# A change to a kernel

A Trainium2 kernel in Tile for eight cores. Each change is traced through the code before it is run; then its result is given, and at the end why.

## The inputs

From the reference program:

~~~python
kernel_name = 'mk_macaron_d1_jaxref_r8_b293f8'
~~~

The reference program's inputs, by name, type and shape, before any split over the cores:

~~~text
L0_attn_x: bfloat16 [2, 2048, 128]
L0_attn_rope_cos: bfloat16 [508, 4]
L0_attn_rope_sin: bfloat16 [508, 4]
L0_attn_wq: bfloat16 [128, 128]
L0_attn_wk: bfloat16 [128, 128]
L0_attn_wv: bfloat16 [128, 128]
L0_attn_wo: bfloat16 [128, 128]
L0_attn_q_norm_w: bfloat16 [8]
L0_attn_k_norm_w: bfloat16 [8]
L0_ffn_gate_w: bfloat16 [8, 128]
L0_ffn_w_gate: bfloat16 [8, 128, 176]
L0_ffn_w_up: bfloat16 [8, 128, 176]
L0_ffn_w_down: bfloat16 [8, 176, 128]
L0_ffn_sw_gate: bfloat16 [128, 176]
L0_ffn_sw_up: bfloat16 [128, 176]
L0_ffn_sw_down: bfloat16 [176, 128]
L0_ffn_shared_gate_w: bfloat16 [1, 128]
~~~

## The kernel

This version passes the check below. Parts that the changes do not touch are left out, as marked.

~~~python
import math
import numpy as np
import ml_dtypes
import concourse.tile as tile
import concourse.bass as bass
from concourse import mybir
A = mybir.ActivationFunctionType
O = mybir.AluOpType
AX = mybir.AxisListType
BF = mybir.dt.bfloat16
F16 = mybir.dt.float16
F32 = mybir.dt.float32
I32 = mybir.dt.int32
GROUPS = [list(range(8))]
NCH = 13
SHIFT = 50.0
BG = 1.8
def input_shard_spec():
    return {}
def _selector():
    s = np.zeros((9, NCH * 128), np.float32)
    for i in range(1584):
        s[i // 176, i] = 1.0
    return s.astype(ml_dtypes.bfloat16)
def _rope_pad():
    t = np.zeros((64, 8), np.float32)
    t[:, 0:4] = 1.0
    return t.astype(ml_dtypes.bfloat16)
class Kern:
    def __init__(self, tc, ins, outs, cp, wp, pp):
        self.tc, self.nc, self.ins, self.out = tc, tc.nc, ins, outs[0]
        self.cp, self.wp, self.pp = cp, wp, pp
    def ps(self, tag, shape, dt, name):
        return self.pp.tile(shape, dt, name=name, tag=tag, bufs=3 if tag == "S" else 1)
    def identity(self):
        nc, cp = self.nc, self.cp
        ones = self.ones = cp.tile([128, 128], F32, name="ones")
        nc.gpsimd.memset(ones[:], 1.0)
        self.mhalf = cp.tile([128, 64], F32, name="mhalf")
        nc.gpsimd.memset(self.mhalf[:], -0.5)
        warm = cp.tile([128, 1], F32, name="warm")
        nc.scalar.activation(warm[:], ones[:, 0:1], A.Silu)
        self.id32 = cp.tile([128, 128], F32, name="id32")
        nc.gpsimd.affine_select(out=self.id32[:], in_=ones[:], compare_op=O.is_equal, fill=0.0, base=0,
                                pattern=[[-1, 128]], channel_multiplier=1)
        self.id16 = cp.tile([128, 128], F16, name="id16")
        nc.gpsimd.tensor_copy(self.id16[:], self.id32[:])
        self.idb = cp.tile([128, 128], BF, name="idb")
        nc.gpsimd.tensor_copy(self.idb[:], self.id32[:])
    def consts(self):
        nc, cp, ins = self.nc, self.cp, self.ins
# ... lines 52 to 54 left out
        warm = self.pewarm = cp.tile([128, 512], BF, name="pe_warm")
        nc.vector.memset(warm[:], 0.0)
        pw = self.ps("S", [128, 2, 512], F32, "pe_warm_out")
        for _ in range(16):
            nc.tensor.matmul(pw[:, 0, :], warm[:, 0:128], warm[:], start=True, stop=True)
        pid = nc.sync.partition_id()
        for h in range(2):
            xb = cp.tile([128, 2, 128], BF, name=f"xb{h}")
# ... lines 63 to 67 left out
        gw = self.gw = cp.tile([9, 128], BF, name="gw")
        nc.scalar.dma_start(out=gw[0:8, :], in_=ins["L0_ffn_gate_w"][:, :])
        nc.scalar.dma_start(out=gw[8:9, :], in_=ins["L0_ffn_shared_gate_w"][:, :])
        self.wg = cp.tile([128, NCH * 128], BF, name="wg")
        self.wu = cp.tile([128, NCH * 128], BF, name="wu")
# ... lines 73 to 76 left out
        self.sel = cp.tile([128, NCH * 128], BF, name="sel")
# ... lines 78 to 80 left out
        self.wd = cp.tile([128, NCH, 128], BF, name="wd")
# ... lines 82 to 84 left out
        wraw = self.wraw = cp.tile([128, 4, 128], BF, name="wraw")
        for i, n in enumerate(("wq", "wk", "wv", "wo")):
            (nc.sync if i % 2 else nc.scalar).dma_start(out=wraw[:, i, :], in_=ins["L0_attn_" + n][:, :])
        nw = cp.tile([128, 2, 8], BF, name="nw")
        for i, n in enumerate(("q_norm_w", "k_norm_w")):
            nc.gpsimd.dma_start(out=nw[:, i, :], in_=ins["L0_attn_" + n][:].unsqueeze(0).broadcast_to([128, 8]))
        dram = self.nc.dram_tensor("rope_tab", [512, 8], BF)
# ... lines 92 to 96 left out
        rb = cp.tile([128, 8], BF, name="rb")
        nc.gpsimd.dma_start(out=rb[0:64, :], in_=padt[:, :])
        nc.gpsimd.dma_start(out=rb[64:128, :], in_=dram[bass.ds(pidg * 64, 64), :])
        self.cos = cp.tile([128, 8], F32, name="cos")
        self.sin = cp.tile([128, 8], F32, name="sin")
# ... lines 102 to 107 left out
        self.wqk = cp.tile([128, 2, 16, 8], F32, name="wqk")
        nc.gpsimd.tensor_scalar(self.wqk[:, 0], nw[:, 0:1, :].broadcast_to([128, 16, 8]), 1.0 / math.sqrt(8.0), None, op0=O.mult)
        nc.gpsimd.tensor_copy(self.wqk[:, 1], nw[:, 1:2, :].broadcast_to([128, 16, 8]))
        self.wcos = cp.tile([128, 2, 16, 8], F32, name="wcos")
        self.wsin = cp.tile([128, 2, 16, 8], F32, name="wsin")
# ... lines 113 to 117 left out
        for h in range(2):
            q = cp.tile([128, 2, 4, 4, 32], F16, name=f"qtok{h}")
            k = cp.tile([128, 2, 2, 4, 32], F16, name=f"ktok{h}")
            v = cp.tile([128, 2, 16, 9], F16, name=f"vown{h}")
# ... lines 122 to 128 left out
            self.kown.append(cp.tile([128, 2, 256], F16, name=f"kown{h}"))
            self.kall.append(cp.tile([128, 8, 2, 256], F16, name=f"kall{h}"))
            self.vall.append(cp.tile([128, 8, 2 * 16 * 9], F16, name=f"vall{h}"))
        self.cTs = [cp.tile([128, 256], F16, name=f"cT{i}") for i in range(2)]
        self.qz = [cp.tile([128, 4, 4, 64], F16, name=f"qz{i}") for i in range(2)]
# ... lines 134 to 137 left out
        self.gwT = None
    def prep_gate(self):
        nc, cp, gw = self.nc, self.cp, self.gw
        pt = self.ps("pv", [128, 9], BF, "pt_gw")
        nc.tensor.transpose(pt[:], gw[:], self.idb[0:9, 0:9])
        self.gwT = cp.tile([128, 9], BF, name="gwT")
        nc.vector.tensor_copy(self.gwT[:, 0:8], pt[:, 0:8])
        nc.vector.tensor_scalar(self.gwT[:, 8:9], pt[:, 8:9], 0.5, None, op0=O.mult)
    def prep_weights(self):
        nc, cp, wraw = self.nc, self.cp, self.wraw
        pw = self.ps("pv", [128, 4, 128], BF, "pt_w")
        for i in range(4):
            nc.tensor.transpose(pw[:, i, :], wraw[:, i, :], self.idb[:])
        self.wqkvo = cp.tile([128, 512], BF, name="wqkvo")
        nc.vector.tensor_copy(self.wqkvo[:], pw[:].rearrange("p a b -> p (a b)"))
    def rsqrt(self, x, scale, eps, n, pre, power=False, pool=True):
        nc, wp = self.nc, self.wp
        v = wp.tile([128, n], F32, name=pre + "_rv", tag=f"rs_v{n}", bufs=2)
        nc.vector.tensor_scalar(v[:], x, scale, eps, op0=O.mult, op1=O.add)
        y = wp.tile([128, n], F32, name=pre + "_rs", tag=f"rs_y{n}", bufs=2)
# ... lines 158 to 160 left out
        sh = wp.tile([128, n], I32, name=pre + "_sh", tag=f"rs_sh{n}", bufs=2)
        nc.vector.tensor_scalar(sh[:], v[:].bitcast(I32), 1, None, op0=O.logical_shift_right)
        nc.vector.tensor_scalar(y[:].bitcast(I32), sh[:], -1.0, float(0x5F3759DF), op0=O.mult, op1=O.add)
        t = wp.tile([128, n], F32, name=pre + "_t", tag=f"rs_t{n}", bufs=2)
# ... lines 165 to 172 left out
        for _ in range(2):
# ... lines 174 to 177 left out
    def ln_steps(self, x, pre, split, res):
        nc, wp = self.nc, self.wp
        g = nc.gpsimd
        st = wp.tile([128, 2, 6], F32, name=pre + "_st", tag="ln_st", bufs=2)
        mv = wp.tile([128, 2, 2], F32, name=pre + "_mv", tag="ln_mv", bufs=2)
# ... lines 183 to 189 left out
        hi = wp.tile([128, 2, 128], F16, name=pre + "_hi", tag="ln_hi", bufs=2)
# ... lines 191 to 196 left out
        xn = wp.tile([128, 2, 128], F32, name=pre + "_xn", tag="ln_xn", bufs=2)
# ... lines 198 to 201 left out
        lo = wp.tile([128, 2, 128], F16, name=pre + "_lo", tag="ln_lo", bufs=2)
# ... lines 203 to 205 left out
    def gating(self, lg, pre, bg, tag="m"):
        nc, wp = self.nc, self.wp
        e = nc.gpsimd if bg else nc.vector
        t8 = wp.tile([128, 2, 8], F32, name=pre + "_t8", tag="f_t8", bufs=2)
        for j in range(2):
            nc.vector.max(t8[:, j, :], lg[:, j, 0:8])
        yield 0.2
        nb = wp.tile([128, 2], F32, name=pre + "_nb", tag="f_nb", bufs=2)
        e.tensor_tensor(nb[:], t8[:, :, 0], t8[:, :, 1], op=O.add)
        e.tensor_scalar(nb[:], nb[:], -0.5, None, op0=O.mult)
        e.memset(t8[:, :, 2:8], 3.0e38)
        yield 0.3, 0.8
        rp = wp.tile([128, 2, 8], F32, name=pre + "_rp", tag="f_rp", bufs=2)
        for j in range(2):
            nc.vector.match_replace(rp[:, j, :], t8[:, j, :], lg[:, j, 0:8], -3.0e38)
        mk = wp.tile([128, 2, 9], F32, name=pre + "_mk", tag="f_mk", bufs=2)
        e.memset(mk[:], 1.0)
        nc.vector.tensor_tensor(mk[:, :, 0:8], rp[:], lg[:, :, 0:8], op=O.not_equal)
        th = wp.tile([128, 2, 9], F32, name=pre + "_th", tag="f_th", bufs=2)
        for j in range(2):
            nc.scalar.activation(th[:, j, 0:8], lg[:, j, 0:8], A.Tanh, bias=nb[:, j:j + 1], scale=1.0)
        nc.scalar.activation(th[:, :, 8], lg[:, :, 8], A.Tanh)
        yield 0.4, 1.0
        c = wp.tile([128, 2, 9], F16, name=pre + "_c", tag="f_c", bufs=2)
        nc.vector.scalar_tensor_tensor(c[:], th[:], 1.0, mk[:], op0=O.add, op1=O.mult)
        yield 0.2, 0.4
        pc = self.ps(tag, [9, 256], F16, pre + "_pc")
        for j in range(2):
            nc.tensor.transpose(pc[:, j * 128:(j + 1) * 128], c[:, j, :], self.id16[:])
        self.cT = self.cTs[self.nc_ % 2]
        self.nc_ += 1
        nc.vector.tensor_copy(self.cT[0:9, :], pc[:])
        yield 0.6
    def spread(self, cT, pre):
        nc = self.nc
        d = nc.dram_tensor(pre + "_cd", [9, 256], F16)
        nc.sync.dma_start(out=d[:, :], in_=cT[0:9, :])
        cb = self.cp.tile([128, NCH, 256], F16, name=pre + "_cb")
        for e in range(9):
            a, end = 176 * e, 176 * e + 176
            while a < end:
                n = min(end, (a // 128 + 1) * 128) - a
                nc.sync.dma_start(out=cb[a % 128:a % 128 + n, a // 128, :], in_=d[e:e + 1, :].broadcast_to([n, 256]))
                a += n
        return cb
    def ffn_bg(self, x, y, pre):
        bg = True
        nc, wp = self.nc, self.wp
        res = []
        yield from self.ln_steps(x, pre, True, res)
        hi, lo = res[0]
        pt = self.ps("m", [128, 4, 128], F16, pre + "_pt")
        for j in range(2):
            nc.tensor.transpose(pt[:, j, :], hi[:, j, :], self.id16[:])
        xT = wp.tile([128, 4, 128], F16, name=pre + "_xT", tag="f_xT", bufs=2)
        for j in range(2):
            nc.tensor.transpose(pt[:, 2 + j, :], lo[:, j, :], self.id16[:])
        nc.vector.tensor_copy(xT[:], pt[:])
        xhT = xT[:, 0:2, :].rearrange("p a b -> p (a b)")
        yield 0.6, 0.3
        pl = self.ps("m", [128, 2, 16], F32, pre + "_pl")
        for j in range(2):
            nc.tensor.matmul(pl[:, j, 0:9], xT[:, j, :], self.gwT[:], start=True, stop=False)
            nc.tensor.matmul(pl[:, j, 0:9], xT[:, 2 + j, :], self.gwT[:], start=False, stop=True)
        lg = wp.tile([128, 2, 9], F32, name=pre + "_lg", tag="f_lg", bufs=2)
        nc.vector.tensor_copy(lg[:], pl[:, :, 0:9])
        yield 0.6, 0.2
        yield from self.gating(lg, pre, bg)
        cT = self.cT
        hh = wp.tile([128, NCH, 256], F16, name=pre + "_h", tag="f_h", bufs=2)
        cb = self.spread(cT, pre)
        for c0 in range(0, NCH, 2):
            n = min(2, NCH - c0)
            rows = 128 if n == 2 else 48
            def mm(w, rhs, name):
                if self.tail:
                    p = self.ps("S", [128, 2, 512], F32, f"{pre}_{name}{c0}")[:, 0, :]
                    for i in range(n):
                        cc = c0 + i
                        nc.tensor.matmul(p[0:rows, i * 256:(i + 1) * 256], w[:, cc * 128:cc * 128 + rows], rhs, start=True, stop=True)
                    return p[0:rows, 0:n * 256]
                p = self.ps("m", [128, 512], F32, f"{pre}_{name}{c0}")
                self.cols += 512
                for i in range(n):
                    cc = c0 + i
                    nc.tensor.matmul(p[0:rows, i * 256:(i + 1) * 256], w[:, cc * 128:cc * 128 + rows], rhs, start=True, stop=True)
                return p[0:rows, 0:n * 256]
            def tl(name):
                return wp.tile([128, 512], F16, name=f"{pre}_{name}{c0}", tag="f_" + name, bufs=2)[0:rows, 0:n * 256]
            hv = hh[0:rows, c0:c0 + n, :].rearrange("p a b -> p (a b)")
            sg = tl("sgb")
            G = mm(self.wg, xhT, "g")
            if self.tail:
                nc.scalar.activation(sg, G, A.Silu)
                yield 0
                U = mm(self.wu, xhT, "u")
# ... lines 302 to 305 left out
            def act(th=th, sg=sg, G=G):
                nc.scalar.activation(th, G, A.Tanh, scale=0.5)
                nc.vector.scalar_tensor_tensor(sg, th, 1.0, G, op0=O.add, op1=O.mult)
            self.deferred.append(act)
            yield 9.0, 1.0
            U = mm(self.wu, xhT, "u")
            nc.vector.scalar_tensor_tensor(hv, U, 0.5, sg, op0=O.mult, op1=O.mult)
            yield 9.0
        for c0 in range(0, NCH, 4):
            m = min(4, NCH - c0)
            rows = 128 if m == 4 else 48
            hv = hh[0:rows, c0:c0 + m, :]
            nc.vector.tensor_tensor(hv, hv, cb[0:rows, c0:c0 + m, :], op=O.mult)
            yield 0.3
        po = self.ps("pv" if self.tail else "m", [128, 2, 128], F32, pre + "_po")
        self.hold = True
        for j in range(2):
            for cc in range(NCH):
                rows = 128 if cc < 12 else 48
                nc.tensor.matmul(po[:, j, :], hh[0:rows, cc, j * 128:(j + 1) * 128], self.wd[0:rows, cc, :], start=(cc == 0), stop=(cc == NCH - 1))
                if cc in (6, 12) and (cc, j) != (12, 1):
                    yield 0.6
        nc.vector.scalar_tensor_tensor(y, po[:], 0.25, x[:], op0=O.mult, op1=O.add)
        self.hold = False
        yield 0.4
    def ffn_fg(self, x, y, pre, power=True, late=False):
        nc, wp, V = self.nc, self.wp, self.nc.vector
        st = wp.tile([128, 2, 6], F32, name=pre + "_st", tag="ln_st", bufs=2)
        mv = wp.tile([128, 2, 2], F32, name=pre + "_mv", tag="ln_mv", bufs=2)
# ... lines 335 to 339 left out
        yield
        if self.gwT is None:
            self.prep_gate()
        hi = wp.tile([128, 2, 128], F16, name=pre + "_hi", tag="ln_hi", bufs=2)
        for j in range(2):
            V.tensor_scalar(hi[:, j, :], x[:, j, :], mv[:, j, 0:1], rs[:, j:j + 1], op0=O.subtract, op1=O.mult)
        yield
        pt = self.ps("S" if late else "m", [128, 4, 128], F16, pre + "_pt")
        xT = wp.tile([128, 4, 128], F16, name=pre + "_xT", tag="f_xT", bufs=2)
        for j in range(2):
            nc.tensor.transpose(pt[:, j, :], hi[:, j, :], self.id16[:])
        V.tensor_copy(xT[:, 0:2], pt[:, 0:2])
        xhT = xT[:, 0:2, :].rearrange("p a b -> p (a b)")
        hh = wp.tile([128, NCH, 256], F16, name=pre + "_h", tag="f_h", bufs=2)
        G, S, C = {}, {}, {}
        def span(p):
            n = 2 if p < 6 else 1
            return 2 * p, n, 128 if n == 2 else 48
        def issue(p):
            c0, n, rows = span(p)
            gu = G[p] = self.ps("S", [128, 2, 512], F32, f"{pre}_gu{p}")
            for a, w in ((0, self.wg), (1, self.wu)):
                for i in range(n):
                    cc = c0 + i
                    nc.tensor.matmul(gu[0:rows, a, i * 256:(i + 1) * 256], w[:, cc * 128:cc * 128 + rows], xhT, start=True, stop=True)
            S[p] = wp.tile([128, 512], F16, name=f"{pre}_sg{p}", tag="f_sgl" if late else "f_sg", bufs=7 if late else 4)
            nc.scalar.activation(S[p][0:rows, 0:n * 256], gu[0:rows, 0, 0:n * 256], A.Silu)
        def mult(p):
            c0, n, rows = span(p)
            hv = hh[0:rows, c0:c0 + n, :].rearrange("p a b -> p (a b)")
            V.tensor_tensor(hv, G[p][0:rows, 1, 0:n * 256], S[p][0:rows, 0:n * 256], op=O.mult)
        def spread(c0):
            m = min(4, NCH - c0)
            rows = 128 if m == 4 else 48
            cs = wp.tile([128, 4, 256], F16, name=f"{pre}_cs{c0}", tag="f_cs", bufs=2)
            CB = self.ps("S", [128, 2, 512], F32, f"{pre}_cb{c0}")
            cv = CB[:].rearrange("p a b -> p (a b)")
            for i in range(m):
                cc = c0 + i
                nc.tensor.matmul(cv[0:rows, i * 256:(i + 1) * 256], self.sel[:, cc * 128:cc * 128 + rows], self.cT[:], start=True, stop=True)
            C[c0] = cs[0:rows, 0:m].rearrange("p a b -> p (a b)")
            nc.scalar.copy(C[c0], cv[0:rows, 0:m * 256])
        def weigh(c0):
            m = min(4, NCH - c0)
            rows = 128 if m == 4 else 48
            hv = hh[0:rows, c0:c0 + m, :].rearrange("p a b -> p (a b)")
            V.tensor_tensor(hv, hv, C[c0], op=O.mult)
        def down(c0):
            for j in range(2):
                for cc in range(c0, min(c0 + 4, NCH)):
                    rows = 128 if cc < 12 else 48
                    nc.tensor.matmul(po[j][:, 0:128], hh[0:rows, cc, j * 128:(j + 1) * 128], self.wd[0:rows, cc, :], start=(cc == 0), stop=(cc == NCH - 1))
        def low():
            xn = wp.tile([128, 2, 128], F32, name=pre + "_xn", tag="ln_xn", bufs=2)
            for j in range(2):
                V.tensor_scalar(xn[:, j, :], x[:, j, :], mv[:, j, 0:1], rs[:, j:j + 1], op0=O.subtract, op1=O.mult)
            lo = wp.tile([128, 2, 128], F16, name=pre + "_lo", tag="ln_lo", bufs=2)
            V.tensor_tensor(lo[:], xn[:], hi[:], op=O.subtract)
            return lo
        def logits(lo, pt, tag="m"):
            for j in range(2):
                nc.tensor.transpose(pt[:, 2 + j, :], lo[:, j, :], self.id16[:])
            V.tensor_copy(xT[:, 2:4], pt[:, 2:4])
            pl = self.ps(tag, [128, 2, 16], F32, pre + "_pl")
            for j in range(2):
                nc.tensor.matmul(pl[:, j, 0:9], xT[:, j, :], self.gwT[:], start=True, stop=False)
                nc.tensor.matmul(pl[:, j, 0:9], xT[:, 2 + j, :], self.gwT[:], start=False, stop=True)
            lg = wp.tile([128, 2, 9], F32, name=pre + "_lg", tag="f_lg", bufs=2)
            return lg, pl
        def rest():
            lo = low()
            yield
            pt = self.ps("m", [128, 4, 128], F16, pre + "_pt2")
            for j in range(2):
                nc.tensor.transpose(pt[:, 2 + j, :], lo[:, j, :], self.id16[:])
            V.tensor_copy(xT[:, 2:4], pt[:, 2:4])
            yield 0.6, 0.3
            pl = self.ps("m", [128, 2, 16], F32, pre + "_pl")
            for j in range(2):
                nc.tensor.matmul(pl[:, j, 0:9], xT[:, j, :], self.gwT[:], start=True, stop=False)
                nc.tensor.matmul(pl[:, j, 0:9], xT[:, 2 + j, :], self.gwT[:], start=False, stop=True)
            lg = wp.tile([128, 2, 9], F32, name=pre + "_lg", tag="f_lg", bufs=2)
            V.tensor_copy(lg[:], pl[:, :, 0:9])
            yield 0.6, 0.2
            yield from self.gating(lg, pre, True)
            C["cb"] = self.spread(self.cT, pre)
            yield 0.1, 8.0
        def rest2():
            cb = C["cb"]
            for c0 in range(0, NCH, 4):
                m = min(4, NCH - c0)
                rows = 128 if m == 4 else 48
                hv = hh[0:rows, c0:c0 + m, :]
                V.tensor_tensor(hv, hv, cb[0:rows, c0:c0 + m, :], op=O.mult)
                yield 0.2
            po = self.ps("m", [128, 2, 128], F32, pre + "_po")
            self.hold = True
            for j in range(2):
                for cc in range(NCH):
                    rows = 128 if cc < 12 else 48
                    nc.tensor.matmul(po[:, j, :], hh[0:rows, cc, j * 128:(j + 1) * 128], self.wd[0:rows, cc, :], start=(cc == 0), stop=(cc == NCH - 1))
                    if cc in (6, 12) and (cc, j) != (12, 1):
                        yield 0.6
            V.scalar_tensor_tensor(y[:], po[:], 0.25, x[:], op0=O.mult, op1=O.add)
            self.hold = False
            yield 0.4, 0.3
        yield
        if late:
            self.rest, self.rest2 = rest, rest2
            for p in range(7):
                issue(p)
                c0, n, rows = span(p)
                su = wp.tile([128, 512], F16, name=f"{pre}_su{p}", tag="f_su", bufs=7)[0:rows, 0:n * 256]
                nc.scalar.copy(su, G[p][0:rows, 1, 0:n * 256])
                hv = hh[0:rows, c0:c0 + n, :].rearrange("p a b -> p (a b)")
                nc.gpsimd.tensor_tensor(hv, su, S[p][0:rows, 0:n * 256], op=O.mult)
                yield
            return
        for p in range(3):
            issue(p)
        lo = low()
        mult(0)
        lg, pl = logits(lo, pt)
        mult(1)
        issue(3)
        V.tensor_copy(lg[:], pl[:, :, 0:9])
        yield
        g = self.gating(lg, pre, False)
        next(g)
        mult(2)
        issue(4)
        next(g)
        mult(3)
        issue(5)
        next(g)
        yield
        mult(4)
        next(g)
        run(g)
        spread(0)
        mult(5)
        issue(6)
        yield
        po = [self.ps(t, [128, 512], F32, f"{pre}_po{t}") for t in ("m", "pv")]
        weigh(0)
        spread(4)
        mult(6)
        down(0)
        weigh(4)
        yield
        spread(8)
        down(4)
        spread(12)
        weigh(8)
        down(8)
        weigh(12)
        yield
        down(12)
        for j in range(2):
            V.scalar_tensor_tensor(y[:, j], po[j][:, 0:128], 0.25, x[:, j, :], op0=O.mult, op1=O.add)
        yield
    def qkv(self, x, h, bg):
        nc, wp, e = self.nc, self.wp, self.nc.vector
        pre = f"a{h}"
        if bg:
            res = []
            yield from self.ln_steps(x, pre, False, res)
            hi = res[0][0]
        else:
            st = wp.tile([128, 2, 6], F32, name=pre + "_st", tag="ln_st", bufs=2)
            mv = wp.tile([128, 2, 2], F32, name=pre + "_mv", tag="ln_mv", bufs=2)
# ... lines 511 to 516 left out
            hi = wp.tile([128, 2, 128], F16, name=pre + "_hi", tag="ln_hi", bufs=2)
            for j in range(2):
                e.tensor_scalar(hi[:, j, :], x[:, j, :], mv[:, j, 0:1], rs[:, j:j + 1], op0=O.subtract, op1=O.mult)
        pt = self.ps("m", [128, 2, 128], F16, pre + "_pt")
        for j in range(2):
            nc.tensor.transpose(pt[:, j, :], hi[:, j, :], self.id16[:])
        xT = wp.tile([128, 2, 128], F16, name=pre + "_xT", tag="a_xT", bufs=2)
        nc.vector.tensor_copy(xT[:], pt[:])
        yield 0.6, 0.3
        raw = wp.tile([128, 2, 384], F32, name=pre + "_raw", tag="a_raw", bufs=1)
        sq = wp.tile([128, 2, 256], F32, name=pre + "_sq", tag="a_sq", bufs=1)
        if bg:
            for j in range(2):
                p = self.ps("m", [128, 512], F32, f"{pre}_qkv{j}")
                nc.tensor.matmul(p[:, 0:384], xT[:, j, :], self.wqkvo[:, 0:384], start=True, stop=True)
                nc.vector.tensor_copy(raw[:, j], p[:, 0:384])
                yield 0.8
            nc.gpsimd.tensor_copy(self.vown[h][:, :, :, 0:8], raw[:, :, 256:384].rearrange("p j (h d) -> p j h d", d=8))
            nc.vector.tensor_tensor(sq[:], raw[:, :, 0:256], raw[:, :, 0:256], op=O.mult)
            yield 0.4
        else:
            ps = [self.ps("m", [128, 512], F32, pre + "_qkv0"), self.ps("pv", [128, 512], F32, pre + "_qkv1")]
            for j in range(2):
                nc.tensor.matmul(ps[j][:, 0:384], xT[:, j, :], self.wqkvo[:, 0:384], start=True, stop=True)
            for j in range(2):
                nc.scalar.activation(sq[:, j, :], ps[j][:, 0:256], A.Square)
            for j in range(2):
                nc.scalar.copy(raw[:, j, 0:256], ps[j][:, 0:256])
            for j in range(2):
                nc.scalar.copy(self.vown[h][:, j, :, 0:8], ps[j][:, 256:384].rearrange("p (h d) -> p h d", d=8))
            yield
        v5 = "p (t g s) d -> p t g (s d)"
        ss = wp.tile([128, 2, 2, 16], F32, name=pre + "_ss", tag="a_ss", bufs=2)
        for a in range(2):
            nc.vector.tensor_reduce(ss[:, a], sq[:, :, 128 * a:128 * a + 128].rearrange("p j (h d) -> p j h d", d=8), axis=AX.X, op=O.add)
        rs2 = self.rsqrt(ss[:].rearrange("p a j h -> p (a j h)"), 0.125, 1e-6, 64, pre, False, bg)
        yield 0.6, 2.0
        for a in (1, 0):
            p = f"{pre}{a}"
            rs = rs2[:, 32 * a:32 * a + 32]
            qn = wp.tile([128, 32, 8], F32, name=p + "_qn", tag="a_qn", bufs=2)
            src = raw[:, :, 128 * a:128 * a + 128].rearrange("p j (h d) -> p j h d", d=8)
            e.tensor_tensor(qn[:].rearrange("p (j h) d -> p j h d", j=2), src, rs.rearrange("p (j h) -> p j h", j=2).unsqueeze(3).broadcast_to([128, 2, 16, 8]), op=O.mult)
            t1 = wp.tile([128, 16, 8], F32, name=p + "_t1", tag="a_t1", bufs=2)
            t2 = wp.tile([128, 16, 8], F32, name=p + "_t2", tag="a_t2", bufs=2)
# ... lines 562 to 564 left out
            t1v, t2v = t1[:].rearrange(v5, t=2, g=4), t2[:].rearrange(v5, t=2, g=4)
            if bg:
                yield 0.5
            if a:
                e.tensor_tensor(self.ktok[h][:, 0, :, :, 0:16], t1v, t2v, op=O.add)
                e.tensor_tensor(self.ktok[h][:, 1, :, :, 0:16], qn[:, 16:32].rearrange(v5, t=2, g=4), self.wqk[:, 1].rearrange(v5, t=2, g=4), op=O.mult)
                if bg:
                    yield 0.4, 0.5
                pk = self.ps("m", [128, 2, 256], F16, pre + "_pk")
                for t in range(2):
                    for j in range(2):
                        nc.tensor.transpose(pk[:, t, j * 128:(j + 1) * 128], self.ktok[h][:, j, t].rearrange("p g c -> p (g c)"), self.id16[:])
                nc.vector.tensor_copy(self.kown[h][:], pk[:])
                self.exchange(h)
                yield 0.8
            else:
                w = self.wqk[:, 0].rearrange(v5, t=2, g=4)
                q1 = qn[:, 16:32].rearrange(v5, t=2, g=4)
                for hg in range(4):
                    t, s = divmod(hg, 2)
                    sl = slice(8 * s, 8 * s + 8)
                    e.tensor_tensor(self.qtok[h][:, 0, hg, :, sl], t1v[:, t, :, sl], t2v[:, t, :, sl], op=O.add)
                    (nc.gpsimd if bg else e).tensor_tensor(self.qtok[h][:, 1, hg, :, sl], q1[:, t, :, sl], w[:, t, :, sl], op=O.mult)
                    if not hg and not bg:
                        yield
                yield 0.4, 0.6
    def qT(self, h, hg, name, pool, tag):
        nc = self.nc
        pq = self.ps("m", [128, 256], F16, f"{name}_pq")
        for j in range(2):
            nc.tensor.transpose(pq[:, j * 128:(j + 1) * 128], self.qtok[h][:, j, hg].rearrange("p g c -> p (g c)"), self.id16[:])
        t = pool.tile([128, 256], F16, name=name, tag=tag, bufs=8)
        nc.vector.tensor_copy(t[:], pq[:])
        return t
    def exchange(self, h):
        with self.tc.collective(replica_groups=GROUPS, shared_outs=[self.kall[h][:], self.vall[h][:]], sems=2) as cc:
            sk, sv = cc.sems
            n = cc.remote_dma_broadcast_einops(self.kall[h][:].rearrange("p r t k -> p r (t k)"), self.kown[h][:].rearrange("p t k -> p (t k)"), remote_sem=sk, repeat="R p f -> S p R f")
            m = cc.remote_dma_broadcast_einops(self.vall[h][:], self.vown[h][:].rearrange("p j h d -> p (j h d)"), remote_sem=sv, repeat="R p f -> S p R f")
            cc.wait_inc(sk, n, acquire=[self.kall[h][:]])
            cc.wait_inc(sv, m, acquire=[self.vall[h][:]])
    def max_hg(self, h, hg):
        nc = self.nc
# ... lines 608 to 622 left out
        m8 = self.wp.tile([128, 4, 2], F32, name=f"m8{h}{hg}", tag="m8", bufs=3)
# ... lines 624 to 626 left out
            pm = [self.ps("S", [128, 2, 512], F32, f"pm{h}{hg}{p}")[:, 0, :] for p in range(2)]
            for p in range(2):
                nc.tensor.matmul(pm[p], blk(1, p), self.kall[h][:, :, t, 64:128], start=True, stop=True)
            pn = self.ps("S", [128, 2, 512], F32, f"pn{h}{hg}")[:, 0, 0:384].rearrange("p (a b) -> p a b", a=6)
# ... lines 631 to 638 left out
        for i, k in enumerate((3, 0, 2)):
            for p in range(2):
                nc.tensor.matmul(pn[:, 2 * i + p, :], blk(k, p), ks, start=True, stop=True)
        for p in range(2 if first else 0):
            nc.vector.reduce_max(m8[:, 0, p:p + 1], pm[p], axis=AX.X)
        nc.vector.tensor_reduce(m8[:, 1:4].rearrange("p a b -> p (a b)"), pn, axis=AX.X, op=O.max)
        e = nc.vector if first else nc.gpsimd
        q = self.qtok[h]
        for u in range(2):
            for half in range(2):
                e.tensor_scalar(q[64 * half:64 * half + 64, :, hg, u::2, 16], m8[64 * u:64 * u + 64, 2 - 2 * half:4 - 2 * half, :],
                                -1.0, -SHIFT, op0=O.mult, op1=O.add)
        if not first:
            yield 0.9, 1.0
        self.qt[h, hg] = self.qT(h, hg, f"qT{h}{hg}", self.wp, "qT")
        yield 0.6, 0.3
    def finish_hg(self, h, hg):
        nc, wp = self.nc, self.wp
        t, s = divmod(hg, 2)
        ot = wp.tile([128, 256], F32, name=f"ot{h}{hg}", tag="t_ot", bufs=2)
        nc.vector.tensor_copy(ot[:], self.pv)
        yield 0.35
        pot = self.ps("m", [128, 2, 4, 32], F32, f"pot{h}{hg}")
        for j in range(2):
            nc.tensor.transpose(pot[:, j].rearrange("p g c -> p (g c)"), ot[:, j * 128:(j + 1) * 128], self.id32[:])
        rl = self.rl[:, h, hg]
        nc.vector.reciprocal(rl, pot[:, :, :, 8])
        nc.vector.tensor_tensor(self.at[h][:, :, t, :, s, :], pot[:, :, :, 0:8], rl.unsqueeze(3).broadcast_to([128, 2, 4, 8]), op=O.mult)
        yield 0.5
    def project(self, h):
        nc, wp = self.nc, self.wp
        pa = self.ps("m", [128, 2, 128], F16, f"pa{h}")
        for j in range(2):
            nc.tensor.transpose(pa[:, j, :], self.at[h][:, j].rearrange("p t g s d -> p (t g s d)"), self.id16[:])
        aT = wp.tile([128, 2, 128], F16, name=f"aT{h}", tag="t_aT", bufs=2)
        nc.vector.tensor_copy(aT[:], pa[:])
        yield 0.6, 0.4
        pw = self.ps("m", [128, 2, 128], F32, f"pw{h}")
        for j in range(2):
            nc.tensor.matmul(pw[:, j, :], aT[:, j, :], self.wqkvo[:, 384:512], start=True, stop=True)
        nc.vector.tensor_tensor(self.x2[h][:], pw[:], self.x1[h][:], op=O.add)
        yield 0.6, 0.4
    def scores(self, h, hg, r):
        nc = self.nc
        t = hg // 2
        qT = self.qt[h, hg]
        S = [self.ps("S", [128, 2, 512], F32, f"S{h}{hg}{r}{sp}") for sp in range(2)]
        for j in range(2):
            for g in range(4):
                nc.tensor.matmul(S[g // 2][:, g % 2, j * 256:(j + 1) * 256], self.kall[h][32 * g:32 * g + 32, r, t, j * 128:(j + 1) * 128],
                                 qT[32 * g:32 * g + 32, :], start=True, stop=True, tile_position=(32 * g, 0))
        return S
    def exps(self, h, hg, r, S):
        P = []
        for sp in range(2):
            p = self.wp.tile([128, 2, 512], BF, name=f"P{h}{hg}{r}{sp}", tag="P", bufs=6)
            self.nc.scalar.activation(p[:], S[sp][:], A.Exp)
            P.append(p)
            if not sp:
                self.flush()
        return P
    def busy(self):
        self.nc.tensor.matmul(self.pvb[:, 256:512], self.pewarm[:, 0:128], self.pewarm[:, 0:256], start=False, stop=False, skip_group_check=True)
        self.cols += 256
    def flush(self):
        for f in self.deferred:
            f()
        self.deferred.clear()
    def step(self, bg, force=False):
        self.flush()
        self.force = force
        return next(bg, 9.0)
    def values(self, h, hg, r, P):
        t, s = divmod(hg, 2)
        v = self.vall[h][:, r, :].rearrange("p (j h d) -> p j h d", j=2, d=9)
        for j in range(2):
            for g in range(4):
                self.nc.tensor.matmul(self.pv[32 * g:32 * g + 9, :], v[:, j, 8 * t + 2 * g + s, :], P[g // 2][:, g % 2, j * 256:(j + 1) * 256],
                                      start=(r == 0 and j == 0), stop=(r == 7 and j == 1), tile_position=(0, 32 * g))
    def attention(self, bg):
        seq = [(h, hg, r) for h in range(2) for hg in range(4) for r in range(8)]
        S = self.scores(*seq[0])
        prev = fin = None
        for i, (h, hg, r) in enumerate(seq):
            self.now = i
            left = BG
            late = bool(self.deferred)
            P = self.exps(h, hg, r, S)
            if i + 1 < len(seq):
                n = seq[i + 1]
                while (n[0], n[1]) not in self.qt:
                    self.step(bg, True)
                S = self.scores(*n)
            if fin:
                run(fin)
                self.finished.add(done)
                left -= 0.9
                fin = None
            elif not late:
                left -= self.step(bg)
            if prev is not None:
                self.values(*prev)
                if prev[2] == 7:
                    while self.hold:
                        self.step(bg, True)
                    done = prev[0:2]
                    fin = self.finish_hg(*done)
                    next(fin)
            prev = (h, hg, r, P)
            self.now = i + 0.5
            while left >= 0.6:
                left -= self.step(bg)
            while self.cols < 768:
                self.busy()
            self.cols = 0
        self.values(*prev)
        self.flush()
        while self.hold:
            self.step(bg, True)
        run(self.finish_hg(1, 3))
        self.force = True
    def attention_exact(self, h):
        nc, wp = self.nc, self.wp
        for hg in range(4):
            nc.vector.memset(self.qtok[h][:, :, hg, :, 16], 0.0)
            q0 = self.qT(h, hg, f"qX{h}{hg}", wp, "q0")
            em = wp.tile([128, 2, 2, 4], F32, name=f"em{h}{hg}", tag="em", bufs=2)
            for g in range(4):
                for j in range(2):
                    for p in range(2):
                        pm = self.ps("S", [128, 2, 512], F32, f"em{h}{hg}{g}{j}{p}")
                        for i in range(2):
                            r0 = 4 * p + 2 * i
                            nc.tensor.matmul(pm[:, i, :], q0[32 * g:32 * g + 32, 128 * j:128 * j + 128],
                                             self.kall[h][32 * g:32 * g + 32, r0:r0 + 2, hg // 2, :], start=True, stop=True, tile_position=(32 * g, 0))
                        nc.vector.reduce_max(em[:, p, j, g:g + 1], pm[:].rearrange("p a b -> p (a b)"), axis=AX.X)
            nc.vector.tensor_tensor(em[:, 0], em[:, 0], em[:, 1], op=O.max)
            nc.vector.tensor_scalar(self.qtok[h][:, :, hg, :, 16], em[:, 0], -1.0, None, op0=O.mult)
            self.qt[h, hg] = self.qT(h, hg, f"qE{h}{hg}", self.wp, "qT")
            for r in range(8):
                self.values(h, hg, r, self.exps(h, hg, r, self.scores(h, hg, r)))
            for _ in self.finish_hg(h, hg):
                pass
    def check(self):
        nc, cp = self.nc, self.cp
        rl = self.rl[:].rearrange("p a b c d -> p (a b c d)")
        ok = cp.tile([128, 64], F32, name="ok")
        nc.vector.tensor_scalar(ok[:], rl, 1.0e-36, None, op0=O.is_ge)
        nc.vector.scalar_tensor_tensor(ok[:], rl, 1.0e25, ok[:], op0=O.is_le, op1=O.mult)
        cnt = cp.tile([128, 1], F32, name="okc")
        nc.vector.reduce_sum(cnt[:], ok[:], axis=AX.X)
        pc = self.ps("m", [1, 1], F32, "okp")
        nc.tensor.matmul(pc[:], cnt[:], self.ones[:, 0:1], start=True, stop=True)
        bad = cp.tile([1, 1], I32, name="bad")
        nc.vector.tensor_scalar(bad[:], pc[:], -1.0, 8192.0, op0=O.mult, op1=O.add)
        return nc.values_load(bad[0:1, 0:1], min_val=0, max_val=8192)
    def chain(self, *gens):
        for g in gens:
            yield from g
    def output(self):
        nc = self.nc
        ya = self.cp.tile([128, 8, 512], BF, name="yall")
        with self.tc.collective(replica_groups=GROUPS, shared_outs=[ya[:]], sems=1) as cc:
            (s,) = cc.sems
            n = cc.remote_dma_broadcast_einops(ya[:], self.y[:].rearrange("p h j c -> p (h j c)"), remote_sem=s, repeat="R p f -> S p R f")
            cc.wait_inc(s, n, acquire=[ya[:]])
        yv = ya[:].rearrange("p r (h j c) -> p r h j c", h=2, j=2)
        for h in range(2):
            o = self.out[h]
            (nc.sync, nc.scalar)[h].dma_start(out=o[512:1536].rearrange("(r p) c -> p r c", p=128), in_=yv[:, :, h, 1, :])
            (nc.scalar, nc.sync)[h].dma_start(out=o[0:512].rearrange("(r p) c -> p r c", p=64), in_=yv[0:64, :, h, 0, :])
            nc.gpsimd.dma_start(out=o[1536:2048].rearrange("(r p) c -> p r c", p=64), in_=yv[64:128, :, h, 0, :])
def run(g):
    for _ in g:
        pass
def kernel(tc, ins, outs):
    with tc.sbuf_pool(name="cp", bufs=1) as cp, tc.sbuf_pool(name="wp", bufs=2) as wp, tc.psum_pool(name="pp", bufs=1) as pp:
        k = Kern(tc, ins, outs, cp, wp, pp)
        k.qt, k.nz, k.finished, k.deferred, k.now, k.force, k.cols = {}, 0, set(), [], 0, False, 0
        k.at = [cp.tile([128, 2, 2, 4, 2, 8], F16, name=f"at{h}") for h in range(2)]
        k.x1 = [cp.tile([128, 2, 128], F32, name=f"x1{h}") for h in range(2)]
        k.x2 = [cp.tile([128, 2, 128], F32, name=f"x2{h}") for h in range(2)]
        k.y = cp.tile([128, 2, 2, 128], BF, name="yb")
        k.rl = cp.tile([128, 2, 4, 2, 4], F32, name="rl")
        k.consts()
        E = mybir.EngineType
        def merge(*gens):
            gens, ready, last = list(gens), {g: 0.0 for g in gens}, None
            while gens:
                if k.hold:
                    g = last
                else:
                    able = [g for g in gens if k.force or ready[g] <= k.now]
                    if not able:
                        yield 9.0
                        continue
                    g = able[0]
                c = next(g, None)
                last = g
                gens.remove(g)
                if c is None:
                    continue
                gens.append(g)
                c, d = c if isinstance(c, tuple) else (c, 0.0)
                ready[g] = k.now + d
                yield c
        def batch1(rest):
            yield from rest
            yield from k.rest2()
            yield from k.qkv(k.x1[1], 1, True)
        def maxes(h, hgs):
            for hg in hgs:
                yield from k.max_hg(h, hg)
        def batch0():
            while (0, 3) not in k.finished:
                yield 0.0, 0.5
            yield from k.project(0)
            yield from k.ffn_bg(k.x2[0], k.y[:, 0], "f20")
        def work(rest):
            yield from merge(maxes(0, (1, 2, 3)), batch1(rest))
            yield from merge(maxes(1, range(4)), batch0())
        def adv(g, n=1):
            for _ in range(n):
                next(g, None)
        nc = tc.nc
        with tc.manual_schedule(engines={E.PE, E.Activation, E.DVE}):
            run(k.ffn_fg(k.x0[0], k.x1[0], "f10", False))
            qa = k.qkv(k.x1[0], 0, False)
            fb = k.ffn_fg(k.x0[1], k.x1[1], "f11", True, True)
            adv(qa)
            k.prep_weights()
            for g, n in ((fb, 1), (qa, 1), (fb, 1), (qa, 1), (fb, 1), (qa, 1), (fb, 5), (qa, 1), (fb, 2)):
                adv(g, n)
            adv(qa)
            gm = k.max_hg(0, 0)
            adv(gm)
            ex = wp.tile([128, 1], F32, name="exp_set")
            nc.scalar.activation(ex[:], k.id32[:, 0:1], A.Exp)
            run(qa)
            run(fb)
            rest = k.rest()
            adv(rest)
            run(gm)
            k.pvb = k.ps("pv", [128, 512], F32, "pv")
            nc.vector.memset(k.pvb[:], 0.0)
            k.pv = k.pvb[:, 0:256]
            bg = work(rest)
            k.attention(bg)
            k.tail = True
            run(k.project(1))
            ft = k.ffn_fg(k.x2[1], k.y[:, 1], "f21")
            for _ in range(5):
                adv(ft)
                adv(bg, 2)
            run(bg)
            bad = k.check()
            run(ft)
        with tc.If(bad != 0):
            for h in range(2):
                k.pv = k.ps("pv", [128, 256], F32, f"pvx{h}")[:]
                nc.vector.memset(k.pv, 0.0)
                k.attention_exact(h)
                run(k.project(h))
                run(k.ffn_fg(k.x2[h], k.y[:, h], f"g2{h}"))
        k.output()
~~~

## The check

Each version is built for the chip and then run in the instruction-level simulator with its race detector on. The run must end, and the outputs must be finite and agree with the reference within bounds. A version can fail by a data race, a semaphore race, a deadlock, NaN or inf, wrong values, a read of memory that it has not written, or a refusal by the build. The simulator fills memory that was never written with NaN and refuses most reads of bytes that still belong to an earlier tile. Tile gives a tile its slot at its first write; tiles of one tag take their slots in the order in which the code first writes them, while other ready work may be reordered; a deadlock over slots is found when the kernel is built.

## Change 1, to the kernel above

~~~diff
--- before.py
+++ after.py
@@ -368,17 +368,19 @@
             c0, n, rows = span(p)
             hv = hh[0:rows, c0:c0 + n, :].rearrange("p a b -> p (a b)")
             V.tensor_tensor(hv, G[p][0:rows, 1, 0:n * 256], S[p][0:rows, 0:n * 256], op=O.mult)
-        def spread(c0):
+        def spread(c0, copy=True):
             m = min(4, NCH - c0)
             rows = 128 if m == 4 else 48
-            cs = wp.tile([128, 4, 256], F16, name=f"{pre}_cs{c0}", tag="f_cs", bufs=2)
             CB = self.ps("S", [128, 2, 512], F32, f"{pre}_cb{c0}")
             cv = CB[:].rearrange("p a b -> p (a b)")
             for i in range(m):
                 cc = c0 + i
                 nc.tensor.matmul(cv[0:rows, i * 256:(i + 1) * 256], self.sel[:, cc * 128:cc * 128 + rows], self.cT[:], start=True, stop=True)
-            C[c0] = cs[0:rows, 0:m].rearrange("p a b -> p (a b)")
-            nc.scalar.copy(C[c0], cv[0:rows, 0:m * 256])
+            C[c0] = cv[0:rows, 0:m * 256]
+            if copy:
+                cs = wp.tile([128, 4, 256], F16, name=f"{pre}_cs{c0}", tag="f_cs", bufs=2)
+                C[c0] = cs[0:rows, 0:m].rearrange("p a b -> p (a b)")
+                nc.scalar.copy(C[c0], cv[0:rows, 0:m * 256])
         def weigh(c0):
             m = min(4, NCH - c0)
             rows = 128 if m == 4 else 48
@@ -396,16 +398,6 @@
             lo = wp.tile([128, 2, 128], F16, name=pre + "_lo", tag="ln_lo", bufs=2)
             V.tensor_tensor(lo[:], xn[:], hi[:], op=O.subtract)
             return lo
-        def logits(lo, pt, tag="m"):
-            for j in range(2):
-                nc.tensor.transpose(pt[:, 2 + j, :], lo[:, j, :], self.id16[:])
-            V.tensor_copy(xT[:, 2:4], pt[:, 2:4])
-            pl = self.ps(tag, [128, 2, 16], F32, pre + "_pl")
-            for j in range(2):
-                nc.tensor.matmul(pl[:, j, 0:9], xT[:, j, :], self.gwT[:], start=True, stop=False)
-                nc.tensor.matmul(pl[:, j, 0:9], xT[:, 2 + j, :], self.gwT[:], start=False, stop=True)
-            lg = wp.tile([128, 2, 9], F32, name=pre + "_lg", tag="f_lg", bufs=2)
-            return lg, pl
         def rest():
             lo = low()
             yield
@@ -455,45 +447,52 @@
                 nc.gpsimd.tensor_tensor(hv, su, S[p][0:rows, 0:n * 256], op=O.mult)
                 yield
             return
-        for p in range(3):
-            issue(p)
+        issue(0)
+        issue(1)
         lo = low()
+        for j in range(2):
+            nc.tensor.transpose(pt[:, 2 + j, :], lo[:, j, :], self.id16[:])
+        issue(2)
+        V.tensor_copy(xT[:, 2:4], pt[:, 2:4])
         mult(0)
-        lg, pl = logits(lo, pt)
-        mult(1)
+        pl = self.ps("m", [128, 2, 16], F32, pre + "_pl")
+        for j in range(2):
+            nc.tensor.matmul(pl[:, j, 0:9], xT[:, j, :], self.gwT[:], start=True, stop=False)
+            nc.tensor.matmul(pl[:, j, 0:9], xT[:, 2 + j, :], self.gwT[:], start=False, stop=True)
+        lg = wp.tile([128, 2, 9], F32, name=pre + "_lg", tag="f_lg", bufs=2)
         issue(3)
         V.tensor_copy(lg[:], pl[:, :, 0:9])
         yield
         g = self.gating(lg, pre, False)
         next(g)
-        mult(2)
+        next(g)
+        mult(1)
         issue(4)
         next(g)
+        mult(2)
+        issue(5)
+        yield
+        next(g)
         mult(3)
-        issue(5)
-        next(g)
-        yield
+        issue(6)
+        run(g)
         mult(4)
-        next(g)
-        run(g)
-        spread(0)
+        po = [self.ps(t, [128, 512], F32, f"{pre}_po{t}") for t in ("m", "pv")]
+        spread(0, False)
         mult(5)
-        issue(6)
-        yield
-        po = [self.ps(t, [128, 512], F32, f"{pre}_po{t}") for t in ("m", "pv")]
-        weigh(0)
         spread(4)
         mult(6)
-        down(0)
-        weigh(4)
         yield
         spread(8)
+        weigh(0)
+        down(0)
+        spread(12, False)
+        weigh(4)
         down(4)
-        spread(12)
+        yield
         weigh(8)
         down(8)
         weigh(12)
-        yield
         down(12)
         for j in range(2):
             V.scalar_tensor_tensor(y[:, j], po[j][:, 0:128], 0.25, x[:, j, :], op0=O.mult, op1=O.add)
@@ -755,7 +754,6 @@
         self.flush()
         while self.hold:
             self.step(bg, True)
-        run(self.finish_hg(1, 3))
         self.force = True
     def attention_exact(self, h):
         nc, wp = self.nc, self.wp
@@ -787,27 +785,38 @@
         nc.vector.scalar_tensor_tensor(ok[:], rl, 1.0e25, ok[:], op0=O.is_le, op1=O.mult)
         cnt = cp.tile([128, 1], F32, name="okc")
         nc.vector.reduce_sum(cnt[:], ok[:], axis=AX.X)
-        pc = self.ps("m", [1, 1], F32, "okp")
-        nc.tensor.matmul(pc[:], cnt[:], self.ones[:, 0:1], start=True, stop=True)
-        bad = cp.tile([1, 1], I32, name="bad")
-        nc.vector.tensor_scalar(bad[:], pc[:], -1.0, 8192.0, op0=O.mult, op1=O.add)
-        return nc.values_load(bad[0:1, 0:1], min_val=0, max_val=8192)
+        all_ = cp.tile([128, 8], F32, name="okall")
+        with self.tc.collective(replica_groups=GROUPS, shared_outs=[all_[:]], sems=1) as cc:
+            (s,) = cc.sems
+            n = cc.remote_dma_broadcast_einops(all_[:].rearrange("p (r f) -> p r f", r=8), cnt[:], remote_sem=s, repeat="R p f -> S p R f")
+            cc.wait_inc(s, n, acquire=[all_[:]])
+        yield
+        tot = cp.tile([128, 1], F32, name="oktot")
+        nc.vector.reduce_sum(tot[:], all_[:], axis=AX.X)
+        pc = self.ps("m", [1, 1], F32, "okp")[:]
+        nc.tensor.matmul(pc, tot[:], self.ones[:, 0:1], start=True, stop=True)
+        self.bad = cp.tile([1, 1], I32, name="bad")
+        nc.vector.tensor_scalar(self.bad[:], pc, -1.0, 65536.0, op0=O.mult, op1=O.add)
+        yield
+    def warm(self, n):
+        for _ in range(n):
+            self.nc.tensor.matmul(self.pw[:, 0, 0:256], self.pewarm[:, 0:128], self.pewarm[:, 0:256], start=True, stop=True)
     def chain(self, *gens):
         for g in gens:
             yield from g
-    def output(self):
+    def output(self, h, name=""):
         nc = self.nc
-        ya = self.cp.tile([128, 8, 512], BF, name="yall")
+        ya = self.cp.tile([128, 8, 256], BF, name=f"yall{h}{name}")
         with self.tc.collective(replica_groups=GROUPS, shared_outs=[ya[:]], sems=1) as cc:
             (s,) = cc.sems
-            n = cc.remote_dma_broadcast_einops(ya[:], self.y[:].rearrange("p h j c -> p (h j c)"), remote_sem=s, repeat="R p f -> S p R f")
+            n = cc.remote_dma_broadcast_einops(ya[:], self.y[:, h].rearrange("p j c -> p (j c)"), remote_sem=s, repeat="R p f -> S p R f")
             cc.wait_inc(s, n, acquire=[ya[:]])
-        yv = ya[:].rearrange("p r (h j c) -> p r h j c", h=2, j=2)
-        for h in range(2):
-            o = self.out[h]
-            (nc.sync, nc.scalar)[h].dma_start(out=o[512:1536].rearrange("(r p) c -> p r c", p=128), in_=yv[:, :, h, 1, :])
-            (nc.scalar, nc.sync)[h].dma_start(out=o[0:512].rearrange("(r p) c -> p r c", p=64), in_=yv[0:64, :, h, 0, :])
-            nc.gpsimd.dma_start(out=o[1536:2048].rearrange("(r p) c -> p r c", p=64), in_=yv[64:128, :, h, 0, :])
+        yv = ya[:].rearrange("p r (j c) -> p r j c", j=2)
+        o = self.out[h]
+        e = (nc.sync, nc.scalar, nc.gpsimd) if h else (nc.sync, nc.sync, nc.sync)
+        e[0].dma_start(out=o[512:1536].rearrange("(r p) c -> p r c", p=128), in_=yv[:, :, 1, :])
+        e[1].dma_start(out=o[0:512].rearrange("(r p) c -> p r c", p=64), in_=yv[0:64, :, 0, :])
+        e[2].dma_start(out=o[1536:2048].rearrange("(r p) c -> p r c", p=64), in_=yv[64:128, :, 0, :])
 def run(g):
     for _ in g:
         pass
@@ -854,6 +863,8 @@
                 yield 0.0, 0.5
             yield from k.project(0)
             yield from k.ffn_bg(k.x2[0], k.y[:, 0], "f20")
+            k.output(0)
+            yield 0.1
         def work(rest):
             yield from merge(maxes(0, (1, 2, 3)), batch1(rest))
             yield from merge(maxes(1, range(4)), batch0())
@@ -885,14 +896,21 @@
             bg = work(rest)
             k.attention(bg)
             k.tail = True
-            run(k.project(1))
+            k.pw = k.ps("S", [128, 2, 512], F32, "pe_warm_tail")
+            k.warm(4)
+            fin, pr = k.finish_hg(1, 3), k.project(1)
             ft = k.ffn_fg(k.x2[1], k.y[:, 1], "f21")
-            for _ in range(5):
-                adv(ft)
-                adv(bg, 2)
+            ck = k.check()
+            for g, n in ((fin, 4), (fin, 4), (pr, 3), (pr, 6), (ft, 0), (ck, 12), (ft, 0)):
+                adv(g)
+                k.warm(n)
             run(bg)
-            bad = k.check()
+            adv(ft)
+            adv(ft)
+            adv(ft)
+            adv(ck)
             run(ft)
+        bad = nc.values_load(k.bad[0:1, 0:1], min_val=0, max_val=65536)
         with tc.If(bad != 0):
             for h in range(2):
                 k.pv = k.ps("pv", [128, 256], F32, f"pvx{h}")[:]
@@ -900,4 +918,5 @@
                 k.attention_exact(h)
                 run(k.project(h))
                 run(k.ffn_fg(k.x2[h], k.y[:, h], f"g2{h}"))
-        k.output()
+            k.output(0, "x")
+        k.output(1)
~~~

### Trace

1. Hunks in order.
 - `spread(c0, copy=True)`: with `copy=False`, `C[c0]` is the PSUM view of an "S" tile. With the copy it is the f_cs tile (bufs 2).
 - `logits` is removed and inlined.
 - The foreground body is reordered over tags S (3 slots of 2 banks), m and pv (1 bank each).
 - `attention` no longer runs `finish_hg(1, 3)`.
 - `check` becomes a generator with a collective over `okall` [128,8] F32; the total is now 65536.
 - `warm(n)` writes `self.pw`.
 - `output(h, name)` sends half of y into `yall{h}{name}`, 4096 bytes per partition.
 - `batch0` calls `k.output(0)`.
 - The tail is rescheduled, and `values_load` moves outside the manual schedule.
 - The If gains `k.output(0, "x")`, and `k.output(1)` follows it.

2. Do the S slots ever need a fourth tile in the foreground? gu0, gu1 and gu2 fill three. `mult(0)` is written before `issue(3)`, `mult(1)` before `issue(4)`, `mult(2)` before `issue(5)` and `mult(3)` before `issue(6)`. Live tiles are then gu4, gu5 and gu6. `mult(4)` precedes `spread(0, False)`, so CB0 takes gu4's slot. `mult(5)` precedes `spread(4)`, so CB4 takes gu5's. `mult(6)` precedes `spread(8)`, so CB8 takes gu6's. `spread(12, False)` comes after `weigh(0)`, the last read of CB0, and after the copy of CB4. Each new first write has a release already in program order, so no slot cycle forms.

3. Does an uncopied C outlive its tile? CB0 is read by `weigh(0)` before CB12 is written, and CB12 is read by `weigh(12)` with no later S tile in this body. f_cs is first written for c0=4 and then for c0=8, which is two buffers with each read once. These reads close.

4. Is the new operand legal? `weigh` does `V.tensor_tensor(hv, hv, C[c0])` with hv in SBUF and C in PSUM. The Trainium skill's PSUM page allows VectorE at most one tensor input from PSUM and any dtype on reads; here there is exactly one. For c0=0 the widths are 1024 against 4×256. For c0=12 they are 48 rows and 256 against 256. Legal.

5. Data order of hh: `weigh(0)` covers chunks 0..3, which `mult(0)` and `mult(1)` wrote. `weigh(4)` needs `mult(2)` and `mult(3)`, `weigh(8)` needs `mult(4)` and `mult(5)`, and `weigh(12)` needs `mult(6)`. All are earlier. Every `down(c0)` follows its own `weigh`, and start at cc=0 and stop at cc=12 hold per po bank. The two groups are in different banks (m and pv), so one start does not clear the other's bits.

6. Tag m in the foreground: pt's last read is `V.tensor_copy(xT[:, 2:4], pt[:, 2:4])`, before pl's first matmul. pl is read into lg before the yield. pc is written and copied in `run(g)`, before po's first write in `down(0)`. Nothing overlaps.

7. Gating steps: its yields are five. The calls are next, next, next, next, then run. The fourth next emits `c`; run emits the pc transposes and the cT copy. `spread(0, False)` reads `self.cT` after that. Correct.

8. Does removing `run(self.finish_hg(1, 3))` leave rl or `at` unfinished? `fin` is advanced twice: to the yield after the `ot` copy, then through the reciprocal and the write of `self.at` to the last yield. `pr` advances twice: aT, then x2[1]. Only then does ft read x2[1], and ck reads rl. Both complete.

9. Is m free when fin takes it? The hold loop in `attention` ends before `tail` is set, and `flush` emits the deferred reader of G. The other printed background m tiles (pt, pl, pc, pa, pw, U) are read before the next yield. fin's `pot` has no yield between its write and last read.

10. `k.pw` takes one S slot while fin, pr, and ft's first two parts use none. Its last write is the `warm(12)` after the first `adv(ck)`, before `run(bg)` allocates S tiles. It is never read, and each matmul starts with start=True from `pewarm`, which was memset. No NaN enters.

11. ck's second part puts `okp` on m. Before it, ft has advanced five times in all: statistics, hi, pt, the body to the lg copy, and the body to `issue(5)`. At that point pl has been read and pc is not yet written. `okp` is read by the `bad` operation before `run(ft)`. The background's po on pv is read within `run(bg)`, before ft's po. pvb's last reader was fin. No cycle.

12. Are ln tags overcommitted? ft holds one hi, mv and rs while bg may still run f20's ln_steps: two users, two buffers. qkv for h=1 finished before its scores. f_h for f21 is written after bg ended. Part of ln_steps and rsqrt is unseen; the printed tags fit.

13. Count arithmetic: each core has 128×64 = 8192 flags, eight cores 65536, and `bad = 65536 - sum`. fp32 is exact for this. The eight columns of `okall` are all filled, one per rank, before `reduce_sum`, through `acquire=[all_[:]]`. `self.bad` is set by the second `adv(ck)`, before `values_load`.

14. Could the collective inside the If hang? Every core now branches on the same global sum, so all enter or none do. That is what the global check provides. The order of collectives is the same program on every core. No core waits for okall before sending cnt, so no cross-core cycle appears. How the builder treats a collective in an If is not shown; no printed line refuses it.

15. Do two writes of `out[0]` race? The outputs are tracked accesses, and the If is scheduled as a unit. With good inputs it is not taken. The send of y[:, 0] follows f20's y write within `batch0`, and `run(bg)` finishes it; ft writes only y[:, 1]. In the If, y[:, 0] is rewritten after a tracked read, into a differently named landing tile. `output(1)` comes after the If and sends the final y[:, 1].

16. Output slices: `yv[:, :, 1, :]` is [128,8,128] and matches `o[512:1536]`; the 64-row halves match rows 0..511 and 1536..2047. Both halves h are stored. SBUF grows by about 4 KiB for the third yall plus 40 bytes or so, so the sum is skipped.

17. Weighing: slots, bank lifetimes, operand rules and row coverage all close. The riskiest new access is VectorE reading CB0 directly while later S tiles are requested; `weigh(0)` standing before `spread(12, False)` closes it. The residual risk is builder behaviour over the conditional collective. The forecast is a pass.

Verdict before the run: it passes the check (chance of passing: 77 in 100).

### Result

The version passed the check.

## Why change 1 passed

A near version deadlocked:

~~~text
concourse.bass_interp.DeadlockException: Deadlock detected!
Tile okp_2985 (needed by I-2986, InstMatmult from kernel.py::797) is waiting for a slot of tag 'S' of pool 'pp' (bufs=3); all of that tag's slots are held by f21_gu3_2942, f21_gu4_2958, f21_gu5_2976.
If the tiles on a line above must be live at the same time, raise bufs= for their tag or give some of them another tag.
Core 0, ins I-2988, InstTensorScalarPtr from kernel.py::799 deadlocked waiting for instruction I-2986, InstMatmult from kernel.py::797 to complete in instruction I-2988
[cut]
~~~

From that version to this one:

~~~diff
--- before.py
+++ after.py
@@ -794,5 +794,5 @@
         tot = cp.tile([128, 1], F32, name="oktot")
         nc.vector.reduce_sum(tot[:], all_[:], axis=AX.X)
-        pc = self.ps("S", [128, 2, 512], F32, "okp")[0:1, 0, 0:1]
+        pc = self.ps("m", [1, 1], F32, "okp")[:]
         nc.tensor.matmul(pc, tot[:], self.ones[:, 0:1], start=True, stop=True)
         self.bad = cp.tile([1, 1], I32, name="bad")
~~~

The easiest place to break is the second `adv(ck)`. By then `ft` has advanced five times: its fourth part ends after `issue(3)` and its fifth after `issue(5)`. `mult(0)`, `mult(1)` and `mult(2)` are written, but `mult(3)` is not, so f21_gu3, f21_gu4 and f21_gu5 hold all three slots of tag "S".

The passing version writes `pc = self.ps("m", [1, 1], F32, "okp")[:]`. Tag "m" has one slot. Its last f21 tile, `pl`, was read by `V.tensor_copy(lg[:], pl[:, :, 0:9])`. Only three of gating's yields have been reached, so its `pc` is not yet allocated. `okp` is read into `self.bad` before `run(ft)` resumes.

The near version put `okp` on "S". Its message shows I-2986, the matmul into okp, waiting for a slot held by gu3, gu4 and gu5, and I-2988 waiting for I-2986. gu3 is freed only after `mult(3)`, a DVE operation written after I-2988 under `manual_schedule`, which includes DVE. That last link is likely: the message does not name `mult(3)`.

The deciding rule, that a tile waits for a slot of its tag held by live tiles, comes from the message; the order comes from the code.

On a chip. No chip run of this version is shown, and a pass in the simulator leaves that open.

The trace in hindsight. The forecast was right. Step 11 decided it: it counts five advances of `ft`, places `okp` on "m" after `pl` was read and before gating's `pc`, and finds `bad` computed before `run(ft)`. The closing step puts the greatest risk on CB0, while the near run shows it at `okp`. Step 11 does not say that "S" is full there, though step 2's order gives it. Step 12 rests partly on left-out parts of ln_steps and rsqrt, and step 14 leaves the builder's treatment of the collective inside the If open. The pass settles that the kernel builds with it; whether the arm was executed is not shown, so its behaviour there stays open.

To carry over. When a generator's next part is interleaved with another whose tiles are half consumed, list the live tiles of each PSUM tag at that point, and check that the new tile's slot is freed by a reader already written, not by one written after it on the same manually scheduled engine.
